# A change to a kernel

A Trainium2 kernel in Tile. Each change is traced through the code before it is run; then its result is given, and at the end why.

## The inputs

From the reference program:

~~~python
kernel_name = 'mk_adj_resnorm_d2_adj_256_068f74'
~~~

The reference program's inputs, by name, type and shape:

~~~text
x: float32 [2708, 256]
adj: float32 [2708, 2708]
L0_gnn_W1: float32 [64, 256]
L0_gnn_W2: float32 [64, 64]
L0_gnn_W3: float32 [64, 256]
L0_gnn_U1: float32 [2, 256, 256]
L0_gnn_U2: float32 [2, 256, 256]
L0_gnn_ln_g: float32 [256]
L0_gnn_ln_b: float32 [256]
L1_gnn_W: float32 [4, 256, 64]
L1_gnn_a: float32 [4, 128, 1]
~~~

## The kernel

This version passes the check below. Parts that the changes do not touch are left out, as marked.

~~~python
from contextlib import ExitStack
import concourse.bass as bass
import concourse.tile as tile
from concourse import mybir
from concourse.masks import make_identity
from concourse._compat import with_exitstack
F32 = mybir.dt.float32
BF16 = mybir.dt.bfloat16
I32 = mybir.dt.int32
AF = mybir.ActivationFunctionType
ALU = mybir.AluOpType
AX = mybir.AxisListType
PSUM = bass.MemoryType.PSUM
P = 128
TOP_P = 0.9
LN_EPS = 1e-5
NEG_SLOPE = 0.2
CHUNK = 512
CHUNKS_0, SORTED_0 = 16, 56
CHUNKS_1, SORTED_1 = 28, 48
SEGS = 7
GUESS = (-15.51493, 1.904322, -0.01908268)
STEP = (0.8376, 6.606, 0.9177, 3.68, 3.28)
JUMP = (0.665, 13.0, 0.2)
NARROW = 26.0
SPEND_BETWEEN, SPEND_1 = 7, (7, 6, 7, 7, 6, 7)
HELD, WAITING = 6, 4
LN2 = 0.6931471805599453
Z_LOW, Z_HIGH = 1e-25, 1e30
# ... lines 30 to 46 left out
):
    nc = tc.nc
    N, D = x.shape
    DA = w1T.shape[1]
    STEPS = u1T.shape[0]
    H, _, FO = gat_w.shape
    DC = D // P
    NT = (N + P - 1) // P
# ... lines 55 to 58 left out
    HT = NT // 2
    groups = []
    for t in range(NT):
        if groups and len(groups[-1]) < 4 and rows[groups[-1][0]] == rows[t]:
            groups[-1].append(t)
        else:
            groups.append([t])
    assert STEPS == 2 and DC == 2 and DA == 64 and H * FO == D
    const = ctx.enter_context(tc.tile_pool(name="const", bufs=1))
    small = ctx.enter_context(tc.tile_pool(name="small", bufs=4))
    def by_tile(dst, src, nt0=0, nt1=NT):
        t = nt0
        while t < nt1:
            u = t
            while u < nt1 and rows[u] == rows[t]:
                u += 1
            nc.sync.dma_start(
                dst[: rows[t], t - nt0 : u - nt0, :],
                src[off[t] : off[u]].rearrange("(t p) d -> p t d", p=rows[t]),
            )
            t = u
    xe = const.tile([P, NT, D + 1], F32, name="xe")
    nc.gpsimd.memset(xe[:, :, D : D + 1], 1.0)
    wx = const.tile([P, DC, D + 2 * H], F32, name="wx")
    ident = const.tile([P, P], F32, name="ident")
    make_identity(nc, ident)
    minus_half = const.tile([P, 1], F32, name="minus_half")
    nc.gpsimd.memset(minus_half, -0.5)
    sb, tj, s_src = (const.tile([P, NT, H], F32, name=k) for k in ("sb", "tj", "s_src"))
    kept = ctx.enter_context(tc.tile_pool(name="kept", bufs=1, space=bass.MemoryType.DRAM))
    vd = [kept.tile([P, D], F32, name=f"v_{t}") for t in range(NT)]
    bad = const.tile([1, 1], I32, name="bad")
    g_sb = const.tile([P, D], F32, name="g_sb")
    b_sb = const.tile([P, D], F32, name="b_sb")
    LATE = 4
    x_late = const.tile([P, LATE, D], F32, name="x_late")
    engines = {nc.tensor.engine, nc.scalar.engine, nc.vector.engine, nc.gpsimd.engine}
    def load_x(dst):
        step = 4
        for t0 in range(0, NT, step):
            by_tile(dst[:, t0:, 0:D], x, t0, min(t0 + step, NT))
    def layernorm(dst, src, m):
        st = small.tile([P, 6], F32, name="ln_st")
        nc.vector.bn_stats(st[:m], src)
        mv = small.tile([P, 2], F32, name="ln_mv")
        nc.vector.bn_aggr(mv[:m], st[:m])
        ve = small.tile([P, 1], F32, name="ln_ve")
        nc.vector.tensor_scalar(ve[:m], mv[:m, 1:2], LN_EPS, None, op0=ALU.add)
        rs = small.tile([P, 1], F32, name="ln_rs")
        nc.gpsimd.tensor_tensor(rs[:m], ve[:m], minus_half[:m], op=ALU.pow)
        yield
        nc.vector.tensor_scalar(
            dst, src, mv[:m, 0:1], rs[:m], op0=ALU.subtract, op1=ALU.mult
        )
    def sources(t, pool, room, queue=nc.sync):
        m = rows[t]
        tp = room()
        for c in range(DC):
            nc.tensor.transpose(tp[:, c, :m], xe[:m, t, c * P : (c + 1) * P], ident[:m, :m])
        xT = pool.tile([P, DC, P], F32, name="xT")
        nc.scalar.copy(xT[:, :, :m], tp[:, 0:DC, :m])
        yield
        wp = room().rearrange("p a b -> p (a b)")
        for c in range(DC):
            nc.tensor.matmul(
                wp[:m, : D + 2 * H], xT[:, c, :m], wx[:, c, :],
                start=(c == 0), stop=(c == DC - 1),
            )
        nc.scalar.activation(sb[:m, t, :], wp[:m, D : D + H], AF.Exp)
        nc.scalar.activation(tj[:m, t, :], wp[:m, D : D + H], AF.Exp, scale=NEG_SLOPE - 1.0)
        nc.scalar.copy(s_src[:m, t, :], wp[:m, D + H : D + 2 * H])
        vt = pool.tile([P, D], F32, name="cs")
        for h in range(H):
            cols = slice(h * FO, (h + 1) * FO)
            nc.scalar.activation(
                vt[:m, cols], wp[:m, cols], AF.Copy, scale=sb[:m, t, h : h + 1]
            )
        queue.dma_start(vd[t][:m], vt[:m])
    def norms(t, xt):
        m = rows[t]
        hh = xe[:m, t, 0:D]
        yield from layernorm(hh, hh, m)
        nc.gpsimd.tensor_mul(hh, hh, g_sb[:m])
        nc.gpsimd.tensor_add(hh, hh, xt[:m])
        yield
        yield from layernorm(hh, hh, m)
        yield
        if t < NT - LATE:
            yield
    GT = 8
    spans = [list(range(g, min(g + GT, NT))) for g in range(0, NT, GT)]
    GW = GT * rows[0]
    assert all(rows[t] == rows[span[0]] for span in spans for t in span)
    shared = [
        kept.tile([len(span) * H, rows[span[0]]], F32, name=f"shared{g}")
        for g, span in enumerate(spans)
    ]
    line = const.tile([GT * H, P], F32, name="line")
    def share(g, tr):
        span, m = spans[g], rows[spans[g][0]]
        k = len(span) * H
        nc.tensor.transpose(
            tr[:k, 0, :m],
            s_src[:m, span[0] : span[-1] + 1, :].rearrange("p t h -> p (t h)"), ident[:m, :m],
        )
        nc.scalar.activation(line[:k, :m], tr[:k, 0, :m], AF.Exp, scale=1.0 - NEG_SLOPE)
        nc.sync.dma_start(shared[g], line[:k, :m])
    def spread(g, r):
        lines = shared[g].rearrange("(t h) m -> h t m", h=H)
        n = len(spans[g]) * rows[spans[g][0]]
        for k in range(2):
            for h in range(2):
                nc.sync.dma_start(
                    r[k][:, h, :n].rearrange("p (t m) -> p t m", t=len(spans[g])),
                    lines[2 * k + h].partition_broadcast(P),
                )
    def room(pool):
        return [
            pool.tile([P, N], F32, name="e")[:, : 2 * GW].rearrange("p (h i) -> p h i", h=2)
            for _ in range(2)
        ]
    def turned(e, m, n, pool, ps, copy):
        grp = groups[n]
        tr = ps.tile([P, 4, P], F32, name="tr")
        for q, t in enumerate(grp):
            nc.tensor.transpose(
                tr[: rows[t], q, :m], e[:m, off[t] : off[t + 1]], ident[:m, :m]
            )
        eT = pool.tile([P, 4, P], F32, name="eT")
        k = rows[grp[0]]
        copy(eT[:k, : len(grp), :m], tr[:k, : len(grp), :m])
        return eT
    def weigh(acc, ahead, m, value, turn_next, between=None):
        for n, grp in enumerate(groups):
            eT, ahead = ahead, turn_next(n + 1)
            for q, t in enumerate(grp):
                nc.tensor.matmul(
                    acc, eT[: rows[t], q, :m], value(t),
                    start=(t == 0), stop=(t == NT - 1),
                )
            if between:
                between(n)
        return ahead
    def general_layer0():
        with ExitStack() as l0:
            rowp = l0.enter_context(tc.tile_pool(name="rowp", bufs=2))
            w0 = l0.enter_context(tc.tile_pool(name="w0", bufs=1))
            w1_sb = w0.tile([P, DC, DA], F32, name="w1_sb")
            w3_sb = w0.tile([P, DC, DA], F32, name="w3_sb")
            w2_sb = w0.tile([P, DA], F32, name="w2_sb")
            u_sb = w0.tile([P, STEPS, 2, DC, D], F32, name="u_sb")
# ... lines 210 to 217 left out
            NB = 24
            halves = w0.tile([P, NB], F32, name="halves")
            for k in range(NB):
                nc.gpsimd.memset(halves[:, k : k + 1], 2.0 ** (-k))
            keep = l0.enter_context(tc.tile_pool(name="keep", bufs=1))
            ep = l0.enter_context(tc.tile_pool(name="ep", bufs=2))
            wk = l0.enter_context(tc.tile_pool(name="wk", bufs=1))
            tpp = l0.enter_context(tc.tile_pool(name="tpp", bufs=4))
            adjp = l0.enter_context(tc.tile_pool(name="adjp", bufs=2))
            ps_lg = l0.enter_context(tc.tile_pool(name="ps_lg", bufs=2, space=PSUM))
            ps_tr = l0.enter_context(tc.tile_pool(name="ps_tr", bufs=2, space=PSUM))
            ps_ac = l0.enter_context(tc.tile_pool(name="ps_ac", bufs=2, space=PSUM))
            ps_sm = l0.enter_context(tc.tile_pool(name="ps_sm", bufs=2, space=PSUM))
            qT = keep.tile([P, N], F32, name="qT")
            kT = keep.tile([P, N], F32, name="kT")
            xf1 = keep.tile([P, NT, D], F32, name="xf1")
            xa1 = keep.tile([P, NT, D], F32, name="xa1")
            rinv = keep.tile([P, NT], F32, name="rinv")
            def project(s, t, src):
                m = rows[t]
                lo, hi = s * DA, (s + 1) * DA
                tp = ps_sm.tile([P, DC, P], F32, name="sm")
                for c in range(DC):
                    nc.tensor.transpose(tp[:, c, :m], src[:m, c * P : (c + 1) * P], ident[:m, :m])
                xT = rowp.tile([P, DC, P], F32, name="xT")
                nc.scalar.copy(xT[:, :, :m], tp[:, :, :m])
                pj = ps_sm.tile([P, 3, P], F32, name="sm")
# ... lines 245 to 250 left out
                h1 = rowp.tile([P, P], F32, name="h1")
                nc.scalar.copy(h1[lo:hi, :m], pj[lo:hi, 0, :m])
                nc.scalar.copy(kT[lo:hi, off[t] : off[t + 1]], pj[lo:hi, 1, :m])
                nc.tensor.matmul(
                    pj[lo:hi, 2, :m], w2_sb[lo:hi, :], h1[lo:hi, :m], start=True, stop=True
                )
                nc.scalar.copy(qT[lo:hi, off[t] : off[t + 1]], pj[lo:hi, 2, :m])
            def scores(s, t):
                m = rows[t]
                lo, hi = s * DA, (s + 1) * DA
                e = ep.tile([P, N], F32, name="e")
                for c0, w in chunks:
                    lg = ps_lg.tile([P, CHUNK], F32, name="lg")
                    nc.tensor.matmul(
                        lg[:m, :w], qT[lo:hi, off[t] : off[t + 1]], kT[lo:hi, c0 : c0 + w],
                        start=True, stop=True,
                    )
                    nc.scalar.copy(e[:m, c0 : c0 + w], lg[:m, :w])
                nmx = small.tile([P, 1], F32, name="nmx")
                nc.vector.tensor_reduce(nmx[:m], e[:m], axis=AX.X, op=ALU.max, negate=True)
                z = small.tile([P, 1], F32, name="z")
                nc.scalar.activation(e[:m], e[:m], AF.Exp, bias=nmx[:m], accum_out=z[:m])
                tau = small.tile([P, 1], F32, name="tau")
                nc.vector.tensor_scalar(tau[:m], z[:m], TOP_P, None, op0=ALU.mult)
                return e, tau
            def top_p(t, e, tau):
                m = rows[t]
                cand = small.tile([P, 1], F32, name="cand")
                mass = small.tile([P, 1], F32, name="mass")
                hit = small.tile([P, 1], F32, name="hit")
                nc.vector.memset(cand, 2.0 ** (-15 + 8))
                def evaluate():
                    scr = wk.tile([P, N], F32, name="scr")
                    nc.vector.scalar_tensor_tensor(
                        scr[:m], e[:m], cand[:m], e[:m],
                        op0=ALU.is_ge, op1=ALU.mult, accum_out=mass[:m],
                    )
                jumps = [8, 4, 2, 1]
                for k, j in enumerate(jumps):
                    evaluate()
                    nxt = jumps[k + 1] if k + 1 < len(jumps) else 0
                    up, down = 2.0 ** nxt, 2.0 ** (nxt - j)
                    nc.vector.tensor_scalar(
                        hit[:m], mass[:m], tau[:m], up - down, op0=ALU.is_ge, op1=ALU.mult
                    )
                    nc.vector.scalar_tensor_tensor(
                        cand[:m], hit[:m], down, cand[:m], op0=ALU.add, op1=ALU.mult
                    )
                bits = small.tile([P, NB], F32, name="bits")
                nc.vector.tensor_scalar(bits[:m], halves[:m], cand[:m], None, op0=ALU.mult)
                nc.vector.tensor_add(cand[:m], cand[:m], bits[:m, 1:2])
                for k in range(1, NB):
# ... lines 303 to 308 left out
                    nc.vector.scalar_tensor_tensor(
                        cand[:m], hit[:m], bits[:m, low : low + 1], cand[:m],
                        op0=ALU.subtract, op1=ALU.add,
                    )
                theta = cand
                nc.vector.scalar_tensor_tensor(
                    e[:m], e[:m], theta[:m], e[:m],
                    op0=ALU.is_ge, op1=ALU.mult, accum_out=mass[:m],
                )
                same = wk.tile([P, N], BF16, name="same")
                n_same = small.tile([P, 1], F32, name="n_same")
                nc.vector.tensor_scalar(
                    same[:m], e[:m], theta[:m], None,
                    op0=ALU.is_equal, op1=ALU.add, accum_out=n_same[:m],
                )
                ntheta = small.tile([P, 1], F32, name="ntheta")
                nc.vector.tensor_scalar(ntheta[:m], theta[:m], -1.0, None, op0=ALU.mult)
                rth = small.tile([P, 1], F32, name="rth")
                nc.vector.reciprocal(rth[:m], theta[:m])
                above = small.tile([P, 1], F32, name="above")
                nc.vector.scalar_tensor_tensor(
                    above[:m], n_same[:m], ntheta[:m], mass[:m], op0=ALU.mult, op1=ALU.add
                )
                need = small.tile([P, 1], F32, name="need")
                nc.vector.tensor_sub(need[:m], tau[:m], above[:m])
                nc.vector.tensor_mul(need[:m], need[:m], rth[:m])
                nc.vector.tensor_scalar(need[:m], need[:m], 0.5, 1.0, op0=ALU.max, op1=ALU.add)
                count = wk.tile([P, N], F32, name="scr")
                nc.vector.tensor_tensor_scan(
                    count[:m], same[:m], same[:m], 0.0, op0=ALU.add, op1=ALU.max
                )
                nc.vector.scalar_tensor_tensor(
                    same[:m], count[:m], need[:m], same[:m], op0=ALU.is_ge, op1=ALU.mult
                )
                nc.vector.scalar_tensor_tensor(
                    e[:m], same[:m], ntheta[:m], e[:m],
                    op0=ALU.mult, op1=ALU.add, accum_out=mass[:m],
                )
                rden = small.tile([P, 1], F32, name="rden")
                nc.vector.reciprocal(rden[:m], mass[:m])
                return rden
            def attend(t, e, rden, cur, dst):
                m = rows[t]
                ac = ps_ac.tile([P, CHUNK], F32, name="ac")
                def turn_next(n):
                    return turned(e, m, n, tpp, ps_tr, nc.scalar.copy) if n < len(groups) else None
                weigh(ac[:m, :D], turn_next(0), m, lambda j: cur[: rows[j], j, 0:D], turn_next)
                nc.scalar.activation(dst, ac[:m, :D], AF.Copy, scale=rden[:m])
            def walk(s, t, dst):
                m = rows[t]
                blk = adjp.tile([P, NT, P], F32, name="blk")
                by_tile(blk[:, :, :m], adjT[:, off[t] : off[t + 1]])
                cur, w = (xe, D + 1) if s == 0 else (xf1, D)
                ac = ps_ac.tile([P, CHUNK], F32, name="ac")
                for j in range(NT):
# ... lines 364 to 368 left out
                if s == 0:
                    rsum = small.tile([P, 1], F32, name="rsum")
                    nc.vector.tensor_scalar(rsum[:m], ac[:m, D : D + 1], 1.0, None, op0=ALU.add)
                    nc.vector.reciprocal(r, rsum[:m])
                own = rowp.tile([P, D], F32, name="own")
                nc.vector.tensor_add(own[:m], ac[:m, :D], cur[:m, t, 0:D])
                nc.vector.tensor_scalar(dst, own[:m], r, None, op0=ALU.mult)
            def finish(t, xf2, xa2):
                m = rows[t]
                terms = (xf1[:m, t, :], xa1[:m, t, :], xf2[:m], xa2[:m])
                yT = rowp.tile([P, STEPS * 2 * DC, P], F32, name="yT")
                for n in range(STEPS):
                    tp = ps_sm.tile([P, 2 * DC, P], F32, name="sm")
# ... lines 382 to 388 left out
                zp = ps_ac.tile([P, CHUNK], F32, name="ac")
                us = u_sb.rearrange("p s k c e -> p (s k c) e")
                for n in range(STEPS * 2 * DC):
# ... lines 392 to 394 left out
                    )
                xt = xe[:m, t, 0:D]
                hh = rowp.tile([P, D], F32, name="hh")
                nc.vector.tensor_add(hh[:m], zp[:m, :D], xt)
                list(layernorm(hh[:m], hh[:m], m))
                nc.vector.tensor_mul(hh[:m], hh[:m], g_sb[:m])
                nc.vector.tensor_add(hh[:m], hh[:m], b_sb[:m])
                nc.vector.tensor_add(hh[:m], hh[:m], xt)
                list(layernorm(xt, hh[:m], m))
            for t in range(NT):
                project(0, t, xe[:, t, 0:D])
            for s in range(STEPS):
                cur = xe if s == 0 else xa1
                ahead = scores(s, 0)
                for t in range(NT):
# ... lines 410 to 415 left out
                    else:
                        xf = rowp.tile([P, D], F32, name="xf2")
                        xa = rowp.tile([P, D], F32, name="xa2")
# ... lines 419 to 421 left out
                    if s == 0:
                        project(1, t, xa)
                    else:
                        finish(t, xf, xa)
            for t in range(NT):
                for _ in sources(t, rowp, lambda: ps_tr.tile([P, 4, P], F32, name="tr")):
                    pass
    def fast_layer0(ep, adjp):
        l0 = ExitStack()
        heldp, finp, rowp, w0, keep, tpp, sortp, keepb, wk = (
            l0.enter_context(tc.tile_pool(name=name, bufs=bufs))
# ... lines 433 to 437 left out
        ps_lg, ps_wk, ps_at, ps_tr = (
            l0.enter_context(tc.tile_pool(name=name, bufs=bufs, space=PSUM))
            for name, bufs in (("ps_lg", 2), ("ps_wk", 1), ("ps_at", 1), ("ps_tr", 2))
        )
        HN = N // 2
# ... lines 443 to 446 left out
        u_sb = w0.tile([P, 2, DC, STEPS, D], F32, name="u_sb")
        wkqk = w0.tile([P, DC, 3, DA], F32, name="wkqk")
        tmp = heldp.tile([P, D], F32, name="xa1")
        w1_raw = tmp[:, 0:P].rearrange("p (c e) -> p c e", c=DC)
        w2_sb = tmp[:DA, P : P + DA]
        w1_sb = heldp.tile([P, D], F32, name="xa1")[:DA].rearrange("p (c d) -> p c d", c=DC)
# ... lines 453 to 456 left out
        xm = keep.tile([P, NT, D], F32, name="xm")
        load_x(xm)
        for s in range(STEPS):
            for k, u in enumerate((u1T, u2T)):
                nc.sync.dma_start(u_sb[:, k, :, s], u[s].rearrange("(c p) e -> p c e", p=P))
        nc.sync.dma_start(g_sb, ln_g.partition_broadcast(P))
        nc.sync.dma_start(b_sb, ln_b.partition_broadcast(P))
        def constant(name, value, width=1, pool=w0):
            c = pool.tile([P, width], F32, name=name)
            nc.gpsimd.memset(c, value)
            return c
# ... lines 468 to 472 left out
        place = w0.tile([P, 8], F32, name="place")
# ... lines 474 to 482 left out
        wants = const.tile([P, NT, SEGS], F32, name="wants")
        haves = const.tile([P, NT, SEGS], F32, name="haves")
        nc.gpsimd.memset(wants, 0.0)
        nc.gpsimd.memset(haves, 0.0)
        ba = keepb.tile([P, NT, D], F32, name="ba")
        qT = keep.tile([P, N], F32, name="qT")
        dram = l0.enter_context(tc.tile_pool(name="dram", bufs=1, space=bass.MemoryType.DRAM))
        c1 = [dram.tile([P, D], F32, name=f"c1_{t}") for t in range(NT)]
        c2 = [dram.tile([P, D], F32, name=f"c2_{t}") for t in range(NT)]
        c3 = {t: dram.tile([P, D], F32, name=f"c3_{t}") for t in range(NT - WAITING)}
        kT = [wk.tile([P, HN], F32, name="junk"), keep.tile([P, HN], F32, name="kT1")]
        rinv = keep.tile([P, NT], F32, name="rinv")
        def query_weights():
            tr = ps_tr.tile([P, 4, P], F32, name="tr")
            for c in range(DC):
                nc.tensor.transpose(tr[:DA, c, :], w1_raw[:, c, :], ident)
            nc.vector.tensor_copy(w1_sb, tr[:DA, 0:DC, :])
            for c in range(DC):
                tr = ps_tr.tile([P, 4, P], F32, name="tr")
                nc.tensor.matmul(
                    tr[:, 0, :DA], w1_sb[:, c, :], w2_sb, start=True, stop=True
                )
                nc.vector.tensor_copy(wkqk[:, c, 1], tr[:, 0, :DA])
# ... lines 506 to 519 left out
        def turn(src, m, tp, copy, xT=None):
            if xT is None:
                xT = rowp.tile([P, DC, P], F32, name="xT")
            for c in range(DC):
                nc.tensor.transpose(
                    tp[:, c, :m], src[:m, c * P : (c + 1) * P], ident[:m, :m]
                )
            copy(xT[:, :, :m], tp[:, 0:DC, :m])
            return xT
        def scores(s, t):
            m = rows[t]
            cols = slice(off[t], off[t + 1])
            e = ep.tile([P, N], F32, name="e")
            halves = e.rearrange("p (h n) -> p h n", h=2)
            zp = small.tile([P, 3], F32, name="zp")
            for n, (c0, w) in enumerate(pieces):
                lg = ps_lg.tile([P, 2, CHUNK], F32, name="lg")
# ... lines 537 to 554 left out
        def new(name, m):
            return small.tile([P, 1], F32, name=name)[:m]
        def tally(t, e, rth, func, name):
            m = rows[t]
            acc = new(name, m)
            junk = wk.tile([P, HN], F32, name="junk").bitcast(BF16)
            nc.scalar.activation(
                junk[:m], e[:m], func, scale=rth, bias=minus1[:m], accum_out=acc
            )
            return acc
# ... lines 565 to 596 left out
        def bound(t, e, z, tau, rth, sign, over):
# ... lines 598 to 614 left out
            scr = wk.tile([P, N], F32, name="scr")
# ... lines 616 to 621 left out
        def candidates(s, t, src):
            m = rows[t]
            size = -(-N // parts[s])
            cand = sortp.tile([P, CHUNKS_1, 8], F32, name="cand")[:m, : parts[s]]
            for n in range(parts[s]):
                if n == parts[s] // 2:
                    yield
                nc.vector.max(cand[:, n, :], src[:m, n * size : min(N, (n + 1) * size)])
            return cand
        def settle(s, t, e, cand, tau):
# ... lines 632 to 636 left out
            work = sortp.tile([P, CHUNKS_1 * 8], F32, name="work")[:m, : parts[s] * 8]
            top = sortp.tile([P, SORTED_0], F32, name="top")[:m, :want]
# ... lines 639 to 642 left out
            sums = sortp.tile([P, SORTED_0], F32, name="sums")[:m, :want]
# ... lines 644 to 654 left out
            if s:
                yield
                need = new("need", m)
                upto = small.tile([P, SEGS], F32, name="upto")[:m]
# ... lines 659 to 670 left out
                nc.vector.tensor_sub(upto, haves[:m, t], upto)
                nc.vector.tensor_scalar(wants[:m, t], upto, need, None, op0=ALU.add)
                few = sortp.tile([P, SEGS, 8], F32, name="few")[:m]
                none = sortp.tile([P, SEGS, 8], F32, name="none")[:m]
# ... lines 675 to 677 left out
                )
                nc.vector.tensor_scalar(none, few, -1.0, None, op0=ALU.add)
                nc.vector.scalar_tensor_tensor(
                    few, few, nxt, none, op0=ALU.mult, op1=ALU.add
                )
                yield
                key = wk.tile([P, N], F32, name="scr")
# ... lines 685 to 687 left out
            yield
            den, rden = new("den", m), new("rden", m)
            nc.vector.scalar_tensor_tensor(
                e[:m], key[:m], nxt, e[:m], op0=ALU.is_gt, op1=ALU.mult, accum_out=den
            )
            nc.vector.reciprocal(rden, den)
            return rden
        def search(s, t):
            e, z, tau = yield from scores(s, t)
            if s:
                seen = yield from survey(t, e, z, tau)
                src, rest = bound(t, e, z, tau, *seen)
            else:
                src, rest = e, tau
            yield
            cand = yield from candidates(s, t, src)
            yield
            ready[t] = e, (yield from settle(s, t, e, cand, rest))
        def walks():
            queue = [
# ... lines 708 to 710 left out
            def load(s, t, j0, j1):
                m = rows[t]
                blk = adjp.tile([P, NT - HT, P], F32, name="blk")
                if (s, t) < (0, 2):
                    nc.gpsimd.memset(blk[:, :, 0:1], 0.0)
                by_tile(blk[:, :, :m], adjT[:, off[t] : off[t + 1]], j0, j1)
                return blk
            blocks = [load(*queue[0]), load(*queue[1])]
            yield
            for n, (s, t, j0, j1) in enumerate(queue):
                m = rows[t]
                cur, w = (xe, D + 1) if s == 0 else (xm, D)
                while s and unfinished:
                    yield True
                blk = blocks.pop(0)
                if n + 2 < len(queue):
                    blocks.append(load(*queue[n + 2]))
                if j0 == 0:
                    ac = ps_wk.tile([P, CHUNK], F32, name="walk")
                    if s and t >= NT - LATE:
                        ca = x_late[:, t - NT + LATE, :]
                        nc.gpsimd.memset(ca[:, 0:1], 0.0)
                    else:
                        ca = finp.tile([P, D], F32, name="ca", bufs=4)
                    if s:
                        cb = finp.tile([P, D], F32, name="cb")
                        nc.sync.dma_start(ca[:m], x[off[t] : off[t + 1], :])
                        nc.sync.dma_start(cb[:m], c2[t][:m])
                        if t in c3:
                            assert t in stored
                            held[t] = finp.tile([P, D], F32, name="cc")
                            nc.sync.dma_start(held[t][:m], c3[t][:m])
                    else:
                        nc.sync.dma_start(ca[:m], c1[t][:m])
                for j in range(j0, j1):
# ... lines 746 to 749 left out
                    if j == NT - 1:
                        doing.append(after_walk0(t, ac, ca) if s == 0 else finish(t, ac, ca, cb))
                        next(doing[-1])
                    yield j == NT - 1
        def after_walk0(t, ac, ca):
            m = rows[t]
            unfinished.add(t)
            r = rinv[:m, t : t + 1]
            xf = rowp.tile([P, D + 1], F32, name="xf")
            nc.vector.tensor_add(xf[:m], ac[:m, : D + 1], xe[:m, t, :])
            nc.vector.reciprocal(r, xf[:m, D : D + 1])
            yield
            nc.gpsimd.tensor_scalar(xf[:m, :D], xf[:m, :D], r, None, op0=ALU.mult)
            nc.gpsimd.tensor_add(xm[:m, t, :], xf[:m, :D], ca[:m])
            unfinished.remove(t)
        pair = []
        def after_attention0(t, xa):
            m = rows[t]
            yield
            if t % 2 == 0:
                pair[:] = [rowp.tile([P, DC, 2 * P], F32, name="xT2", bufs=1)]
            both = pair[0]
            xT = both[:, :, m * (t % 2) : m * (t % 2 + 1)]
            tp = ps_tr.tile([P, 4, P], F32, name="tr")
            turn(xa, m, tp, nc.scalar.copy, xT)
            yield
            if t % 2:
                pj = ps_tr.tile([P, 4, P], F32, name="tr").rearrange("p a b -> p (a b)")
# ... lines 778 to 780 left out
        def terms1(t, xT):
            m = rows[t]
            cy = ps_tr.tile([P, 4, P], F32, name="tr").rearrange("p a b -> p (a b)")
            for c in range(DC):
                nc.tensor.matmul(
                    cy[:m], xT[:, c, :], u_sb[:, 0, c].rearrange("p s e -> p (s e)"),
                    start=(c == 0), stop=(c == DC - 1),
                )
            cs = rowp.tile([P, D], F32, name="cs")
            nc.scalar.copy(cs[:m], cy[:m, 0:D])
            nc.scalar.copy(xe[:m, t, 0:D], cy[:m, D : 2 * D])
            nc.gpsimd.dma_start(c1[t][:m], cs[:m])
        def terms2(t, xT):
            m = rows[t]
            cy = ps_tr.tile([P, 4, P], F32, name="tr").rearrange("p a b -> p (a b)")
            for c in range(DC):
                nc.tensor.matmul(
                    cy[:m], xT[:, c, :m], u_sb[:, 1, c].rearrange("p s e -> p (s e)"),
                    start=(c == 0), stop=(c == DC - 1),
                )
            cs = rowp.tile([P, D], F32, name="cs")
            nc.scalar.copy(cs[:m], cy[:m, 0:D])
            nc.scalar.copy(ba[:m, t, :], cy[:m, D : 2 * D])
            nc.gpsimd.dma_start(c2[t][:m], cs[:m])
        def finish(t, ac, ca, cb):
            m = rows[t]
            xt = xe[:m, t, 0:D]
            xw = rowp.tile([P, D], F32, name="xw")[:m]
            nc.vector.tensor_add(xw, ac[:m, :D], xm[:m, t, :])
            yield
            nc.scalar.activation(xw, xw, AF.Copy, scale=rinv[:m, t : t + 1])
            while t not in held:
                yield
            nc.gpsimd.tensor_add(xt, ca[:m], cb[:m])
            nc.gpsimd.tensor_add(xt, xt, xw)
            nc.gpsimd.tensor_add(xt, xt, held.pop(t)[:m])
            nc.gpsimd.tensor_add(ca[:m], ca[:m], b_sb[:m])
            if t < NT - LATE:
                yield
                yield from norms(t, ca)
                yield from sources(t, rowp, lambda: ps_tr.tile([P, 4, P], F32, name="tr"))
        going, doing, unfinished, stored = [], [], set(), set()
        ready, held = {}, {}
        stream = walks()
        owed = [0]
        def advance(parts):
            for g in list(parts):
                if next(g, parts) is parts:
                    parts.remove(g)
        def slot(spend, begin=None):
            advance(going)
            if begin and begin[1] < NT:
                going.append(search(*begin))
                next(going[-1])
            advance(doing)
            owed[0] += spend
            while owed[0] > 0:
                owed[0] -= 1
                if next(stream, True):
                    break
        def step(s, cur, spend):
            first = None
            for t in range(NT):
                m = rows[t]
                e, rden = ready[t]
                ac = ps_at.tile([P, CHUNK], F32, name="att")
                if s == 0 and t == NT - 1:
                    next(stream)
                if s and t == NT - 2:
                    share(0, ps_tr.tile([P, 4, P], F32, name="tr"))
# ... lines 851 to 853 left out
                def between(n):
                    last = n == len(groups) - 1
                    if last:
                        xa = heldp.tile([P, D], F32, name="xa1")
                        nc.scalar.activation(xa[:m], ac[:m, :D], AF.Copy, scale=rden)
                        if s and t in c3:
                            nc.gpsimd.dma_start(c3[t][:m], xa[:m])
                            stored.add(t)
                        elif s:
                            held[t] = xa
                        else:
                            doing.append(after_attention0(t, xa))
                    slot(spend[n], (s, t + 3) if n == len(groups) - 2 else None)
                def turn_next(n):
                    u = t + n // len(groups)
                    if u == NT:
                        return None
                    return turned(ready[u][0], rows[u], n % len(groups), tpp, ps_tr, nc.scalar.copy)
                first = weigh(
                    ac[:m, :D], first or turn_next(0), m,
                    lambda j: cur[: rows[j], j, 0:D], turn_next, between,
                )
                ready.pop(t)
        def layer1_weights():
            tmp = wk.tile([P, N], F32, name="scr")
# ... lines 879 to 889 left out
            for c in range(DC):
                nc.gpsimd.tensor_copy(wx[:, c, 0:D], wg[:, c].rearrange("p h o -> p (h o)"))
                for k in range(2):
                    lo = FO * (1 - k)
                    nc.vector.tensor_mul(pr, wg[:, c], ga[:, :, lo : lo + FO])
                    nc.vector.tensor_reduce(
                        wx[:, c, D + k * H : D + (k + 1) * H], pr, axis=AX.X, op=ALU.add
                    )
        x_turned = ba.rearrange("p t d -> p (t d)")[:, : DC * N].rearrange(
            "p (c n) -> p c n", c=DC
        )
        def turn_x(grp):
            k = rows[grp[0]]
            w, c0 = k * len(grp), off[grp[0]]
            tp = ps_lg.tile([P, 2, CHUNK], F32, name="lg")
            for c in range(DC):
                for q, t in enumerate(grp):
# ... lines 907 to 909 left out
                    )
                copy = nc.vector.tensor_copy if c else nc.scalar.copy
                copy(x_turned[:, c, c0 : c0 + w], tp[:, c, :w])
            return c0, w
        with tc.manual_schedule(engines=engines):
            query_weights()
            ahead = turn_x(groups[0])
            for n in range(len(groups)):
# ... lines 918 to 920 left out
                pj = ps_tr.tile([P, 4, P], F32, name="tr").rearrange("p a b -> p (a b)")
# ... lines 922 to 926 left out
            for n in range(10):
                slot(0, (0, n // 4) if n in (0, 4, 9) else None)
                for t in range(n * NT // 10, (n + 1) * NT // 10):
                    terms1(t, x_turned[:, :, off[t] : off[t + 1]])
# ... lines 931 to 934 left out
            for t in range(3):
                for n in range(6):
                    slot(SPEND_BETWEEN, None if n else (1, t))
                    if (t, n) == (2, 2):
                        break
# ... lines 940 to 943 left out
        def verdict(room):
            good = small.tile([P, 2, NT], F32, name="good")
            for s, r in enumerate(sorted_):
                z, nxt, most, above, left = facts[s]
                ok, more = good[:, s, :], small.tile([P, NT], F32, name="more")
                nc.vector.tensor_tensor(ok, most, nxt, op=ALU.is_le)
                nc.vector.scalar_tensor_tensor(
                    ok, nxt, 0.0, ok, op0=ALU.is_gt, op1=ALU.mult
                )
                if s:
                    yield
                    nc.vector.tensor_tensor(wants, wants, haves, op=ALU.min)
                    nc.vector.tensor_reduce(more, wants, axis=AX.X, op=ALU.max)
                    nc.vector.scalar_tensor_tensor(
                        ok, more, 8.0, ok, op0=ALU.is_le, op1=ALU.mult
                    )
                    yield
                    nc.vector.tensor_tensor(more, most, nxt, op=ALU.is_equal)
                    nc.vector.tensor_add(above, above, left)
                    nc.vector.tensor_scalar(above, above, float(r), None, op0=ALU.is_lt)
                    nc.vector.tensor_mul(more, more, above)
                    nc.vector.scalar_tensor_tensor(
                        ok, more, 0.0, ok, op0=ALU.is_equal, op1=ALU.mult
                    )
                    yield
                    nc.vector.scalar_tensor_tensor(
                        ok, left, float(r), ok, op0=ALU.is_lt, op1=ALU.mult
                    )
                else:
                    nc.vector.tensor_add(more, above, left)
                    nc.vector.scalar_tensor_tensor(
                        ok, more, float(r), ok, op0=ALU.is_equal, op1=ALU.mult
                    )
                yield
                nc.vector.scalar_tensor_tensor(
                    ok, z, Z_LOW, ok, op0=ALU.is_gt, op1=ALU.mult
                )
                nc.vector.scalar_tensor_tensor(
                    ok, z, Z_HIGH, ok, op0=ALU.is_lt, op1=ALU.mult
                )
            total = small.tile([P, 1], F32, name="total")
            nc.vector.tensor_reduce(
                total, good.rearrange("p s t -> p (s t)"), axis=AX.X, op=ALU.add
            )
            yield
            pt = room()[0:1, 0, 0:1]
            nc.tensor.matmul(pt, total, ones, start=True, stop=True)
            yield
            nc.vector.tensor_scalar(
                bad, pt, -1.0, float(2 * NT * P), op0=ALU.mult, op1=ALU.add
            )
        l0.close()
        return ahead, verdict
    def layer1(ep, adjp, r=None, verdict=None):
        l1 = ExitStack()
        pp, pj, rp, keep = (
            l1.enter_context(tc.tile_pool(name=name, bufs=bufs))
            for name, bufs in (("pp", 2), ("pj", 1), ("rp", 1), ("keep1", 1))
        )
        DEEP = 3
        ps_u = l1.enter_context(tc.tile_pool(name="ps_u", bufs=2, space=PSUM))
        ps_v = l1.enter_context(tc.tile_pool(name="ps_v", bufs=1, space=PSUM))
        first = list(range(GT, NT - LATE)) + list(range(GT)) + list(range(NT - LATE, NT))
        v = {}
        for t in reversed(first):
            v[t] = keep.tile([P, H, FO], F32, name=f"v{t}")
        def aux():
            return ps_u.tile([P, H, P], F32, name="aux")
        def neighbours(g, j):
            k = rows[j]
            i0, i1 = off[spans[g][0]], off[spans[g][-1] + 1]
            bar = adjp.tile([P, NT - HT, P], F32, name="blk")
            bar = bar.rearrange("p t d -> p (t d)")[:k, : i1 - i0]
            nc.sync.dma_start(bar, adjT[off[j] : off[j + 1], i0:i1])
            nc.scalar.activation(bar, bar, AF.Sign)
            nc.scalar.activation(bar, bar, AF.Square)
            if j in spans[g]:
                own = bar[:, off[j] - i0 : off[j + 1] - i0]
                nc.vector.tensor_tensor(own, own, ident[:k, :k], op=ALU.max)
            return bar
        def settle(g, t, val, den, u, last):
            m = rows[t]
            cols = slice(off[t] - off[spans[g][0]], off[t + 1] - off[spans[g][0]])
            for q in range(2):
                nc.tensor.transpose(u[:m, q, :], val[:, q, cols], ident)
            nc.tensor.transpose(u[:m, 2, :], den[:, cols], ident)
            rden = small.tile([P, H], F32, name="rden")
            nc.vector.reciprocal(
                rden[:m], u[:m, 2, :].rearrange("p (h o) -> p h o", h=H)[:, :, 0]
            )
            res = pp.tile([P, H, FO], F32, name="res", bufs=3)
            sums = u[:m, 0:2, :].rearrange("p q (h o) -> p (q h) o", h=2)
            if last and t % 2:
                nc.vector.tensor_tensor(
                    res[:m], sums, rden[:m].unsqueeze(2).to_broadcast([m, H, FO]), op=ALU.mult
                )
            else:
                for h in range(H):
                    nc.scalar.activation(
                        res[:m, h, :], sums[:, h, :], AF.Copy, scale=rden[:m, h : h + 1]
                    )
            yield
            flat = res[:m].rearrange("p h o -> p (h o)")
            nc.gpsimd.tensor_add(flat, flat, xe[:m, t, 0:D])
            yield
            o = pp.tile([P, D], F32, name="o")[:m]
            yield from layernorm(o, flat, m)
            if last:
                nc.sync.dma_start(out[off[t] : off[t + 1], :], o)
                return
            yield
            nc.scalar.dma_start(out[off[t] : off[t + 1], :], o)
        if r is None:
            share(0, aux())
            r = room(ep)
            spread(0, r)
        order = [
            (g, n, j) for g in range(len(spans))
            for n, j in enumerate(range(NT) if g else first)
        ]
        cuts = []
        for span in spans:
            gw = off[span[-1] + 1] - off[span[0]]
            cuts.append([(c, min(CHUNK, gw - c)) for c in range(0, gw, CHUNK)])
        targets, masks, probs, acc = {0: r}, {}, {}, {}
        def mask(n):
            if n < len(order):
                g, _, j = order[n]
                if g == 0:
                    nc.sync.dma_start(
                        v[j][: rows[j]].rearrange("p h o -> p (h o)"), vd[j][: rows[j]]
                    )
                masks[n] = neighbours(g, j)
        def weights(n):
            if n < len(order):
                g, _, j = order[n]
                k, gw = rows[j], off[spans[g][-1] + 1] - off[spans[g][0]]
                probs[n] = [pj.tile([P, GW], F32, name=f"pt{h}_{n % DEEP}") for h in range(H)]
                bar = masks.pop(n)
                for h, pt in enumerate(probs[n]):
                    nc.vector.scalar_tensor_tensor(
                        pt[:k, :gw], targets[g][h // 2][:k, h % 2, :gw], tj[:k, j, h : h + 1],
                        bar, op0=ALU.max, op1=ALU.mult,
                    )
        def values(n, heads):
            g, at, j = order[n]
            k, at = rows[j], dict(start=(at == 0), stop=(at == NT - 1), skip_group_check=True)
            for c, (c0, w) in enumerate(cuts[g]):
                for h in heads:
                    q = h % 2
                    nc.tensor.matmul(
                        acc[h // 2][c][q * FO : (q + 1) * FO, :w],
                        v[j][:k, h, :], probs[n][h][:k, c0 : c0 + w], **at,
                    )
        def denominators(n):
            g, at, j = order[n]
            k, at = rows[j], dict(start=(at == 0), stop=(at == NT - 1), skip_group_check=True)
            for c, (c0, w) in enumerate(cuts[g]):
                for h in range(H):
                    nc.tensor.matmul(
                        acc[2][c][h * 32 : (h + 1) * 32, :w],
                        sb[:k, j, h : h + 1].to_broadcast([k, 32]),
                        probs[n][h][:k, c0 : c0 + w], **at,
                    )
            del probs[n]
        def prepared(t):
            yield from norms(t, x_late[:, t - NT + LATE, :])
            yield from sources(t, pp, aux, nc.scalar)
        late = [prepared(t) for t in range(NT - LATE, NT)] if verdict else []
        if verdict:
            late.append(verdict(aux))
        rest, running = [], []
        def beside(g, i):
            for part in late[:2]:
                if next(part, late) is late:
                    late.remove(part)
            for part in list(running):
                if next(part, running) is running:
                    running.remove(part)
            if rest and i >= 2 and i % 2 == 0:
                running.append(settle(*rest.pop(0)[:4], aux(), False))
                next(running[-1])
            if i == NT // 2 and g + 1 < len(spans):
                share(g + 1, aux())
                if g % 2:
                    targets[g + 1] = room(ep)
                else:
                    targets[g + 1] = [rp.tile([P, 2, GW], F32, name=f"r{q}") for q in range(2)]
                spread(g + 1, targets[g + 1])
# ... lines 1133 to 1136 left out
        for n in range(0, len(order), 2):
# ... lines 1138 to 1141 left out
            if i == 0:
                acc = [
                    [ps_v.tile([P, CHUNK], F32, name=f"acc{k}_{c}") for c in range(len(cuts[g]))]
# ... lines 1145 to 1147 left out
            if last:
                val = pp.tile([P, 2, GW], F32, name="val", bufs=1)
                den = pp.tile([P, GW], F32, name="den", bufs=1)
            for u in (n, n + 1):
                for k in range(2):
                    values(u, (2 * k, 2 * k + 1))
                    if last and u > n:
                        for c, (c0, w) in enumerate(cuts[g]):
                            copy = nc.scalar.copy if c == 0 else nc.vector.tensor_copy
                            copy(val[:, k, c0 : c0 + w], acc[k][c][:, :w])
            for u in (n, n + 1):
                denominators(u)
            if last:
                for c, (c0, w) in enumerate(cuts[g]):
                    copy = nc.scalar.copy if c == 0 else nc.vector.tensor_copy
                    copy(den[:, c0 : c0 + w], acc[2][c][:, :w])
                assert not rest
                rest = [(g, t, val, den) for t in spans[g]]
            else:
                beside(g, i + 1)
            weights(n + 3)
            mask(n + 4)
        assert not late
        homes = [ps_v.tile([P, CHUNK], F32, name=f"acc{k}_{c}") for k in range(2) for c in range(2)]
        while rest or running:
            for part in list(running):
                if next(part, running) is running:
                    running.remove(part)
            if rest:
                u = homes.pop(0).rearrange("p (h m) -> p h m", h=H) if homes else aux()
                running.append(settle(*rest.pop(0), u, True))
                next(running[-1])
        l1.close()
    with ExitStack() as both:
        adjp = both.enter_context(tc.tile_pool(name="adjp", bufs=3))
        ep = both.enter_context(tc.tile_pool(name="ep", bufs=3))
        left = fast_layer0(ep, adjp)
        with tc.manual_schedule(engines=engines):
            layer1(ep, adjp, *left)
    flag = nc.values_load(bad[0:1, 0:1])
    with tc.If(flag > 0):
        general_layer0()
        with ExitStack() as again:
            adjp = again.enter_context(tc.tile_pool(name="adjp", bufs=3))
            ep = again.enter_context(tc.tile_pool(name="ep", bufs=3))
            layer1(ep, adjp)
_ARGS = [
# ... lines 1195 to 1207 left out
_OUT = ((2708, 256), "float32")
def kernel(**inputs):
    import numpy as _np
    import concourse.bacc as _bacc
    import concourse.tile as _tile
    from concourse import mybir as _mybir
    from concourse.bass_utils import run_bass_kernel_spmd as _run
    nc = _bacc.Bacc("TRN2", target_bir_lowering=False, num_devices=1)
    arrays, args = {}, []
    for name, source, order in _ARGS:
        a = _np.asarray(inputs[source])
        a = _np.ascontiguousarray(a if order is None else a.transpose(order))
        arrays[f"in_{name}_dram"] = a
        args.append(
            nc.dram_tensor(
# ... lines 1223 to 1227 left out
    args.append(nc.dram_tensor("out_0_dram", shape, dt, kind="ExternalOutput").ap())
# ... lines 1229 to 1233 left out
~~~

## The check

Each version is built for the chip and then run in the instruction-level simulator with its race detector on. The run must end, and the outputs must be finite and agree with the reference within bounds. A version can fail by a data race, a semaphore race, a deadlock, NaN or inf, wrong values, a read of memory that it has not written, or a refusal by the build. The simulator fills memory that was never written with NaN and refuses most reads of bytes that still belong to an earlier tile. Tile gives a tile its slot at its first write; tiles of one tag take their slots in the order in which the code first writes them, while other ready work may be reordered; a deadlock over slots is found when the kernel is built.

## Change 1, to the kernel above

~~~diff
--- before.py
+++ after.py
@@ -110,6 +110,18 @@
         nc.vector.tensor_scalar(
             dst, src, mv[:m, 0:1], rs[:m], op0=ALU.subtract, op1=ALU.mult
         )
+    def layernorm_beside(dst, src, m):
+        col = {k: small.tile([P, 1], F32, name=f"lb_{k}")[:m] for k in ("nm", "sq", "rs", "nb")}
+        nm, sq, rs, nb = col.values()
+        nc.scalar.activation(dst, src, AF.Copy, accum_out=sq)
+        nc.gpsimd.tensor_scalar(nm, sq, -1.0 / D, None, op0=ALU.mult)
+        yield
+        nc.scalar.activation(dst, src, AF.Square, bias=nm, accum_out=sq)
+        nc.gpsimd.tensor_scalar(sq, sq, 1.0 / D, LN_EPS, op0=ALU.mult, op1=ALU.add)
+        nc.gpsimd.tensor_tensor(rs, sq, minus_half[:m], op=ALU.pow)
+        nc.gpsimd.tensor_mul(nb, nm, rs)
+        yield
+        nc.scalar.activation(dst, src, AF.Identity, scale=rs, bias=nb)
     def sources(t, pool, room, queue=nc.sync):
         m = rows[t]
         tp = room()
@@ -134,14 +146,15 @@
                 vt[:m, cols], wp[:m, cols], AF.Copy, scale=sb[:m, t, h : h + 1]
             )
         queue.dma_start(vd[t][:m], vt[:m])
-    def norms(t, xt):
+    def norms(t, xt, norm=layernorm, other=None):
         m = rows[t]
         hh = xe[:m, t, 0:D]
-        yield from layernorm(hh, hh, m)
-        nc.gpsimd.tensor_mul(hh, hh, g_sb[:m])
-        nc.gpsimd.tensor_add(hh, hh, xt[:m])
+        h2 = hh if other is None else other()[:m]
+        yield from norm(h2, hh, m)
+        nc.gpsimd.tensor_mul(h2, h2, g_sb[:m])
+        nc.gpsimd.tensor_add(h2, h2, xt[:m])
         yield
-        yield from layernorm(hh, hh, m)
+        yield from norm(hh, h2, m)
         yield
         if t < NT - LATE:
             yield
@@ -1031,7 +1044,7 @@
             nc.vector.reciprocal(
                 rden[:m], u[:m, 2, :].rearrange("p (h o) -> p h o", h=H)[:, :, 0]
             )
-            res = pp.tile([P, H, FO], F32, name="res", bufs=3)
+            res = pp.tile([P, H, FO], F32, name="res", bufs=5)
             sums = u[:m, 0:2, :].rearrange("p q (h o) -> p (q h) o", h=2)
             if last and t % 2:
                 nc.vector.tensor_tensor(
@@ -1047,10 +1060,20 @@
             nc.gpsimd.tensor_add(flat, flat, xe[:m, t, 0:D])
             yield
             o = pp.tile([P, D], F32, name="o")[:m]
-            yield from layernorm(o, flat, m)
             if last:
+                st = small.tile([P, 6], F32, name="ln_st")[:m]
+                mv = small.tile([P, 2], F32, name="ln_mv")[:m]
+                ve, rs, nb = (small.tile([P, 1], F32, name=f"ln_{k}")[:m] for k in ("ve", "rs", "nb"))
+                nc.vector.bn_stats(st, flat)
+                nc.vector.bn_aggr(mv, st)
+                nc.vector.tensor_scalar(ve, mv[:, 1:2], LN_EPS, None, op0=ALU.add)
+                nc.gpsimd.tensor_tensor(rs, ve, minus_half[:m], op=ALU.pow)
+                nc.gpsimd.tensor_scalar(nb, mv[:, 0:1], rs, -1.0, op0=ALU.mult, op1=ALU.mult)
+                yield
+                nc.scalar.activation(o, flat, AF.Identity, scale=rs, bias=nb)
                 nc.sync.dma_start(out[off[t] : off[t + 1], :], o)
                 return
+            yield from layernorm_beside(o, flat, m)
             yield
             nc.scalar.dma_start(out[off[t] : off[t + 1], :], o)
         if r is None:
@@ -1107,15 +1130,21 @@
                     )
             del probs[n]
         def prepared(t):
-            yield from norms(t, x_late[:, t - NT + LATE, :])
+            yield from norms(
+                t, x_late[:, t - NT + LATE, :], layernorm_beside,
+                lambda: pp.tile([P, D], F32, name="h2", bufs=4),
+            )
             yield from sources(t, pp, aux, nc.scalar)
-        late = [prepared(t) for t in range(NT - LATE, NT)] if verdict else []
+        late = []
         if verdict:
-            late.append(verdict(aux))
+            late += [[k, prepared(NT - LATE + k)] for k in range(LATE)]
+            late.append([LATE, verdict(aux)])
         rest, running = [], []
         def beside(g, i):
-            for part in late[:2]:
-                if next(part, late) is late:
+            for part in list(late):
+                if part[0] > 0:
+                    part[0] -= 1
+                elif next(part[1], late) is late:
                     late.remove(part)
             for part in list(running):
                 if next(part, running) is running:
@@ -1170,13 +1199,12 @@
         assert not late
         homes = [ps_v.tile([P, CHUNK], F32, name=f"acc{k}_{c}") for k in range(2) for c in range(2)]
         while rest or running:
-            for part in list(running):
-                if next(part, running) is running:
-                    running.remove(part)
+            new = []
             if rest:
                 u = homes.pop(0).rearrange("p (h m) -> p h m", h=H) if homes else aux()
-                running.append(settle(*rest.pop(0), u, True))
-                next(running[-1])
+                new = [settle(*rest.pop(0), u, True)]
+                next(new[0])
+            running = [p for p in running[::-1] if next(p, running) is not running][::-1] + new
         l1.close()
     with ExitStack() as both:
         adjp = both.enter_context(tc.tile_pool(name="adjp", bufs=3))
~~~

### Trace

1. Hunks in order.
 - `layernorm_beside`: new tags `lb_nm`, `lb_sq`, `lb_rs`, `lb_nb` in `small` (bufs=4), work on ScalarE and GpSimd, two yields.
 - `norms`: parameters `norm` and `other`, intermediate `h2`.
 - `settle`: `res` bufs 3 to 5.
 - `settle`, last branch: bn statistics, new tag `ln_nb`, final ScalarE Identity. The other branch calls `layernorm_beside`.
 - `prepared`: passes `layernorm_beside` and a `pp` tag `h2` (bufs=4).
 - `late`: `[delay, generator]` entries; `beside` steps all that are due.
 - Drain loop: the new settle goes first, then older ones, newest first.

2. Arithmetic of `layernorm_beside`. The first activation leaves the row sum in `sq`; `nm = -sum/D`. The second computes `Square(src + nm)` with its sum in `sq`, then `sq/D + LN_EPS`, `rs = sq^-0.5`, `nb = nm*rs`. Identity gives `src*rs - mean*rs`, which is the layernorm without gain. Does `accum_out` add to an old value? The passing code gives it fresh, unwritten small tiles (`acc` in `tally`, whose memory would be NaN), so it overwrites. The variance is a sum of squares plus 1e-5, so `pow` gets a positive base.

3. Could `dst` alias `src`? That would ruin it, since the Square result lands in `dst` before Identity reads `src`. Calls: `norm(h2, hh, m)` with `h2` from `pp`, `norm(hh, h2, m)`, and `layernorm_beside(o, flat, m)`. All are distinct buffers. `finish` calls `norms(t, ca)`, where `other` is None and `norm` is `layernorm`; that function works in place because bn_stats reads before the one write. The alias suspicion falls.

4. Operands. `Identity` takes `scale=rs`, `bias=nb`, both `[m,1]` F32 in SBUF; the Trainium skill (ScalarE: Activation LUTs) allows per-partition pointers for both. Every GpSimd operand here is SBUF, none PSUM. `gpsimd.tensor_scalar` with a pointer already occurs with `r`; here `rs` is a pointer and -1.0 an immediate. `AF.Copy` with `accum_out` has no bias pointer; the accumulator output belongs to ACTIVATE in general.

5. Steps of `prepared`. Next 1: Copy and nm. 2: Square and rs. 3: Identity, mul, add. 4, 5, 6: second norm. 7: transposes and `xT`. 8: `wp`, exps, `vt`, DMA. Part k starts at beside k+1 and ends at k+8: besides 8, 9, 10, 11. Formerly, two at a time with six nexts each, they ended at 6, 6, 12, 12.

6. Is that in time for the readers? With NT=22, `first` is 8..17, 0..7, 18..21, so late tiles are positions 18 to 21. With only the printed `beside(g, i + 1)`, ten calls fall in span 0, while the old version needed twelve before `vd[20]`; also `i % 2 == 0` could never hold. A second call lies in the unprinted lines, giving beside(i) for each i. The printed `mask(n + 4)` meets position 18 at n=14, after beside 16; any slightly earlier unprinted mask is still well beyond 11. The last end moved from 12 to 11, so the latest producer is not later than before. Tile 18 ends at 8 instead of 6, still far ahead of its reader.

7. `small` slots for `lb_*`. First writes: b1 k0, b2 k1, b3 k2, b4 k0 second norm, b4 k3, b5 k1, b6 k2, b7 k3. The fifth takes slot 1, whose last reader (k0 Identity) was at b3. The sixth takes slot 2: k1 Identity at b4. The seventh takes slot 3: b5. The eighth takes slot 4: k0's second Identity at b6. All releases precede in program order. `h2` has four slots for four tiles.

8. PSUM tag `aux` (bufs=2). In `sources` both rooms are written and read within one step. Verdict has delay 4 and seven yields, so its nexts are b5 to b12: `pt` matmul at b11, read at b12. At b11 k3's `wp` comes before it; at b12 the late loop reads `pt` before `share(g + 1, aux())` at i=11. No third tile lands while `pt` is held. `xT` (2 slots): k0 written b7, read b8 ahead of k1's; likewise later.

9. `late.remove(part)` compares lists holding generators, which compare by identity, and iteration is over a copy. The 12 besides finish before `assert not late`.

10. Non-last settles. Nexts: 1 `res`, 2 add, 3 Copy into `o`, 4 Square, 5 Identity, 6 DMA. Starts at i=2,4,...,16. `o` of item a is held from T+2 to T+5; item c starts at T+4 and writes `o` at T+6. Two slots suffice. `res` is held five besides, about three live, with five slots. The item from i=16 reaches next 5 at i=20; its DMA falls in the following call or the drain.

11. Drain. Each iteration: a new item at next 1, the previous at 2, the one before at 3, the one before that at 4. `res` has four live of five; item n reuses n-5, finished earlier. `o` is first written at next 4 and leaves by DMA at once; item n reuses n-2, already issued. `ln_rs` and `ln_nb` live over two iterations with four slots. Newest-first stepping does not swap first writes inside a tag, since items are one step apart. The six items take four `homes` and two `aux`; `u` is read only at next 1. The comprehension reads the old `running` as sentinel until rebinding, which is sound.

12. Cross-engine order. On the scheduled engines, every new wait points to an earlier instruction: ScalarE Copy, GpSimd nm, ScalarE Square, GpSimd rs, ScalarE Identity. The write of `sq` by Square after GpSimd's read is a tracked dependency. GpSimd chains stay within each core's own partitions.

13. Space. `h2` adds 4096 bytes, `res` 2048, the small tags 5*4*32 = 640. Layer 1 with GW near 1000 sums roughly: pj 47 KiB, ep 32 KiB, v 22 KiB, adjp 16.5 KiB, rp 15.5 KiB, pp 27 KiB, const 34 KiB, small 5 KiB, about 199 KiB of the usable 208. Layer 0 grows by only the 640 bytes; its full total cannot be formed, as pool counts are left out.

14. Weighing. No certain fault was found. The riskiest new access is the read of `vd[t]`, `tj` and `sb` for tiles 18 to 21 after longer generators; the step-all loop in `beside` closes it by ending them at beside 11. Residual risks are the 640 bytes in layer 0 and a builder rule on Copy with an accumulator. The forecast is a pass.

Verdict before the run: it passes the check (chance of passing: 83 in 100).

### Result

The version passed the check. It also gave the right result on a Trainium2 chip.

## Why change 1 passed

A near version deadlocked:

~~~text
DeadlockException: Deadlock detected!
Tile res_13322 (needed by I-13323, InstActivation from kernel.py::1055) is waiting for a slot of tag 'res' (without tag= or offset=, a tile's tag is its name) of pool 'pp' (bufs=3); all of that tag's slots are held by res_13270, res_13278, res_13300.
If the tiles on a line above must be live at the same time, raise bufs= for their tag or give some of them another tag.
  line 1257, in kernel: with _tile.TileContext(nc) as tc:
~~~

From that version to this one:

~~~diff
--- before.py
+++ after.py
@@ -1045,5 +1045,5 @@
                 rden[:m], u[:m, 2, :].rearrange("p (h o) -> p h o", h=H)[:, :, 0]
             )
-            res = pp.tile([P, H, FO], F32, name="res", bufs=3)
+            res = pp.tile([P, H, FO], F32, name="res", bufs=5)
             sums = u[:m, 0:2, :].rearrange("p q (h o) -> p (q h) o", h=2)
             if last and t % 2:
~~~

The tightest place is the drain loop, where `new = [settle(*rest.pop(0), u, True)]` is stepped before the older items. A last item writes `res` at step 1 and last reads it at step 4, in `nc.scalar.activation(o, flat, AF.Identity, scale=rs, bias=nb)`.

With three slots, t=19 writes `res` on VectorE ahead of the Identity of t=16. That Identity is on ScalarE, which can run on, so it frees a slot. Then t=20, an even tile, writes `res` by ScalarE activations. The slots are held by t=17, 18 and 19, and the Identity that frees t=17 comes later on ScalarE itself, which `manual_schedule` keeps in code order. That is the cycle.

The message names `InstActivation` and three holders. Counting tiles and instructions from the code gives the id gaps 8, 22 and 22, exactly 13270, 13278, 13300, 13322. So the mapping to t=17, 18, 19 and 20 is very likely, though the message prints no t.

The line `res = pp.tile([P, H, FO], F32, name="res", bufs=5)` closes it: four are live at most, and t=21 reuses the slot of t=16, whose Identity stands earlier. Four slots should suffice by the same count (not run). The rule comes from the message and the stated slot rule. The chip result was reported separately.

The trace in hindsight. Step 11 decided it: "`res` has four live of five; item n reuses n-5" is the true protection, though it did not show that three slots would close a ScalarE cycle.

Step 10 is false in "about three live". On its own timetable the Identity of item a at T+4 precedes the new item in that beside, so two are live.

Step 6 holds in "after beside 16" by the trace's own count: it numbers the calls from 1 (step 8 puts b12 at i=11), so the printed `beside(g, i + 1)` at n=14, with index 15, is the sixteenth call.

Steps 6, 8 and 10 rest on an unprinted second call of `beside`; steps 5 and 7 only count calls. Whether `share(g + 1, aux())` meets a held `pt` in step 8 depends on it; two slots suffice either way, because `wp` is already read.

The result settles the doubts on layer 0 space and on Copy with an accumulator.

To carry over. When a drain loop under a manual schedule is changed to start the new item before stepping the older ones, count the live tiles per tag at that first write, and check whether the read that frees the slot stands later on the writer's own engine.
